# A change to a kernel

A Trainium2 kernel in Tile. Each change is traced through the code before it is run; then its result is given, and at the end why.

## The inputs

The reference program's inputs, by name, type and shape:

~~~text
x: float32 [3327, 256]
adj: float32 [3327, 3327]
L0_gnn_W: float32 [256, 256]
L0_gnn_b: float32 [256]
L1_gnn_W_proj: float32 [256, 256]
L1_gnn_b_proj: float32 [256]
L1_gnn_W_gcn: float32 [256, 256]
L1_gnn_b_gcn: float32 [256]
L2_gnn_W: float32 [256, 256]
L3_gnn_W1: float32 [64, 256]
L3_gnn_W2: float32 [64, 64]
L3_gnn_W3: float32 [64, 256]
L3_gnn_U1: float32 [2, 256, 256]
L3_gnn_U2: float32 [2, 256, 256]
L3_gnn_ln_g: float32 [256]
L3_gnn_ln_b: float32 [256]
~~~

## The kernel

This version passes the check below. Parts that the changes do not touch are left out, as marked.

~~~python
import functools
import itertools
import math
from contextlib import ExitStack, nullcontext
import concourse.bass as bass
import concourse.tile as tile
from concourse import mybir
from concourse.masks import make_identity
from concourse._compat import with_exitstack
F32 = mybir.dt.float32
I32 = mybir.dt.int32
I16 = mybir.dt.int16
# ... lines 13 to 18 left out
N = 3327
D = 256
DA = 64
P = 128
T = 26
NP = T * P
LAST = N - (T - 1) * P
LAST_ROWS = slice(0, LAST // 16 * 16), slice(LAST // 16 * 16, LAST)
NC = D // P
H = T // 2
# ... lines 29 to 37 left out
PIECE = 6
TOPK = 700
TOP_P = 0.9
EPS = 1e-5
# ... lines 42 to 72 left out
):
    nc = tc.nc
    const = ctx.enter_context(tc.tile_pool(name="const", bufs=1))
    nodes = ctx.enter_context(tc.tile_pool(name="nodes", bufs=2))
    keys = ctx.enter_context(tc.tile_pool(name="keys", bufs=1))
    slabs = ctx.enter_context(tc.tile_pool(name="slabs", bufs=6))
    ps_tr = ctx.enter_context(tc.tile_pool(name="ps_tr", bufs=2, space=PSUM))
    ps_acc = ctx.enter_context(tc.tile_pool(name="ps_acc", bufs=2, space=PSUM))
    ps_row = ctx.enter_context(tc.tile_pool(name="ps_row", bufs=2, space=PSUM))
    dram = ctx.enter_context(tc.tile_pool(name="dram", bufs=1, space=bass.MemoryType.DRAM))
    ident = const.tile([P, P], F32, name="ident")
# ... lines 84 to 105 left out
    def rsqrt(dst, src, eps=None):
        if eps is not None:
            nc.gpsimd.tensor_scalar(dst, src, eps, None, ALU.add)
            src = dst
        return nc.gpsimd.tensor_tensor(dst, src, minus_half[:, : dst.shape[1]], ALU.pow)
# ... lines 111 to 113 left out
    z_dram = dram.tile([P, T, D], F32, name="z_dram")
# ... lines 115 to 117 left out
    rinv = const.tile([P, T], F32, name="rinv")
# ... lines 119 to 123 left out
    def new_acc(name):
        return ps_acc.tile([P, 512], F32, tag="acc", name=name)
    def one_bank(name):
        return ps_row.tile([P, 2, 512], F32, tag="row", name=name)[:, 0, :]
# ... lines 128 to 135 left out
    def run(steps, at=None):
        for k in steps:
            for what in (at or {}).get(k, ()):
                what()
    def merged(*plans):
        out = {}
        for p in plans:
            for k, v in p.items():
                out.setdefault(k, []).extend(v)
        return out
    last_copied, last_turned, last_exp, last_found, last_scaled, last_key = ([] for _ in range(6))
    def slab_tile(name):
        return slabs.tile([P, PIECE, P], F32, tag="slab", name=name)
# ... lines 149 to 175 left out
        width = rhs.shape[2]
# ... lines 177 to 187 left out
        acc = new_acc()
# ... lines 189 to 199 left out
            made.append(ps_acc.tile([P, 512], F32, tag="acc", name=f"acc_{name}"))
            return made[0]
        for _ in rows_times_steps(acc, e, rhs, pool, name):
# ... lines 203 to 227 left out
        acc = bank(f"pkq_{name}")
# ... lines 229 to 237 left out
        at = slice(m * P, m * P + n)
# ... lines 239 to 251 left out
    def layers_0_to_2(again):
        tag = "b" if again else "a"
        lctx = ExitStack()
        xp = lctx.enter_context(tc.tile_pool(name=f"xp{tag}", bufs=1))
        work = lctx.enter_context(tc.tile_pool(name=f"work{tag}", bufs=2))
        small = lctx.enter_context(tc.tile_pool(name=f"small{tag}", bufs=3))
# ... lines 258 to 284 left out
        ts = xp.tile([P, 4, H, P + 1], F32, name=f"ts{tag}")
        def open_raw():
            return lctx.enter_context(tc.tile_pool(name=f"raw{tag}", bufs=2 if again else 3))
        class Nodes:
            def __init__(self, name, half=P):
                self.tile = new_nodes(name)
                self.rows = self.tile[:, :, :D]
                self.parts = self.tile[:, :, : 2 * half].rearrange(
                    "p (i k) (j f) -> p i k j f", i=2, j=2
                )
# ... lines 295 to 298 left out
            def block(self, i, j, k, n):
                return self.parts[:, i, k, j, :n]
# ... lines 301 to 311 left out
            return ps_acc.tile([P, 512], F32, tag="acc", name=name)
        roots = []
        def measured(name, x2):
            st = small.tile([P, 2, 6], F32, tag="st", name=f"st_{name}")
            mv = small.tile([P, 2, 2], F32, tag="mv", name=f"mv_{name}")
# ... lines 317 to 323 left out
        def normed(name, x2, dst, mv, r, split=False):
# ... lines 325 to 359 left out
            def __init__(self, layer, p, rhs, x2):
                self.layer, self.p, self.rhs = layer, p, rhs
                self.pool = work, "xT", 2
                self.bank = bank
                self.name = f"{tag}{layer}_{p}"
                self.x2 = x2
                if layer:
                    self.measure()
                    self.apply()
                of_first = [self.hidden_turned, self.second] if again else [self.hidden]
                self.stages = [self.turn, *{0: [self.plain], 1: of_first, 3: [self.keys]}[layer]]
# ... lines 371 to 434 left out
        class Feed:
            def __init__(self, layer, order, load_x, change=None, count=None, keep=(), many=lambda p: 1):
                self.layer, self.order, self.load_x, self.many = layer, order, load_x, many
                self.change, self.count, self.keep, self.made = change, count, keep, []
                self.quads, self.ready, self.x2, self.done = {}, {}, {}, [0, 0]
                self.to_count, self.to_add = None, {}
# ... lines 441 to 469 left out
            def adding(self, p, c):
# ... lines 471 to 488 left out
                last = nc.vector.tensor_tensor(s4, a12, s2, ALU.subtract)
# ... lines 490 to 522 left out
            def store(self, n):
                while self.made and self.made[0][0] <= n:
                    _, dst, src = self.made.pop(0)
                    with tc.issue_after(self.loaded.ins):
                        nc.sync.dma_start(dst, src)
        PLACE = {1: (0, 0), 2: (0, P + 1), 5: (0, 2 * P + 2), 4: (1, 3 * P), 7: (1, P), 3: (1, 2 * P), 6: (1, 0)}
        class Product:
            def __init__(self, layer, p, rhs, feed, width=P):
                self.p, self.rhs, self.feed, self.width = p, rhs, feed, width
                self.name = f"{tag}{layer}_{p}"
                self.acc = ps_row.tile([P, 2, 512], F32, tag="row", name=f"acc_{self.name}")
                self.n = 0
            def steps(self, c, first, last):
                quads = dict(zip((1, 2, 3, 4, 5, 6, 7), self.feed.ready[self.p, c]))
                for n, (g, at) in PLACE.items():
                    wide = self.width if n in (1, 2, 5) else P
                    for k in range(first, last):
                        if n in (4, 5, 6, 7):
                            t = ts[:, {5: 0, 6: 1, 7: 2, 4: 3}[n], k, :wide]
                        else:
                            i, j = {1: (0, 0), 2: (1, 0), 3: (1, 1)}[n]
                            t = self.rhs.block(i, j, k, wide)
                        nc.tensor.matmul(
                            self.acc[:, g, at : at + wide], quads[n][:, k - CUTS[c][0], :], t,
                            start=(k == 0 and n in (1, 4)), stop=(k == H - 1 and n in (5, 6)),
                            skip_group_check=True,
                        )
                        yield self.n
                        self.n += 1
# ... lines 552 to 572 left out
        def products(rhs, feed, finish, pair_after, following, counted, begin):
            todo, pair = [], None
            for p in range(H):
# ... lines 576 to 594 left out
                with tc.high_priority() if p == H - 1 else nullcontext():
                    finish(p, x2, y, p3)
                    pair = pair_after(p, x2)
# ... lines 598 to 601 left out
        class Double:
            def __init__(self, layer, p, rhs, feed, w):
                self.p, self.rhs, self.feed, self.w = p, rhs, feed, w
                self.many = min(2, H - p)
                self.width = self.many * P
                self.name = f"{tag}{layer}_{p}"
                accs = [
                    ps_row.tile([P, 2, 512], F32, tag="row", name=f"acc_{self.name}_{i}") for i in range(2)
                ]
                self.acc = {
                    n: accs[b // 2][:, b % 2, i * self.width : (i + 1) * self.width]
                    for n, (b, i) in {2: (0, 0), 1: (0, 1), 4: (1, 0), 5: (1, 1), 6: (2, 0), 3: (2, 1), 7: (3, 0)}.items()
                }
                self.banks = [accs[0][:, b, : 2 * self.width] for b in range(2)]
                self.n = 0
            def steps(self, c, first, last):
                quads = dict(zip((1, 2, 3, 4, 5, 6, 7), self.feed.ready[self.p, c]))
                for n in (1, 2, 5, 4, 6, 3, 7):
                    slab = by_tile(quads[n], self.many)
                    for k in range(first, last):
                        if n in (4, 5, 6, 7):
                            t = ts[:, {5: 0, 6: 1, 7: 2, 4: 3}[n], k, :P]
                        else:
                            i, j = {1: (0, 0), 2: (1, 0), 3: (1, 1)}[n]
                            t = self.rhs.block(i, j, k, P)
                        nc.tensor.matmul(
                            self.acc[n], t, slab[:, :, k - cuts(self.many)[c][0], :],
                            start=(k == 0 and n in (1, 5, 6, 7)), stop=(k == H - 1 and n in (2, 4, 3, 7)),
                            skip_group_check=True,
                        )
                        yield self.n
                        self.n += 1
            def result(self):
                def both(x):
                    return x.to_broadcast([P, 2, self.width])
# ... lines 637 to 700 left out
                lambda name: ps_row.tile([P, 2, 512], F32, tag="row", name=name)[:, 0, :],
# ... lines 702 to 712 left out
        def counter(i):
# ... lines 714 to 731 left out
            def done(p, many=1):
                m = p + i * H
                pc = bank(f"pc_{m}")
                s = sums.pop(p)
                for t in range(many):
                    nc.tensor.matmul(pc[:, t : t + 1], s[:, t, 0, :], ones, start=True, stop=True)
                with tc.high_priority():
                    nc.vector.tensor_copy(counts[:, m : m + many], pc[:, :many])
# ... lines 740 to 892 left out
        else:
# ... lines 894 to 901 left out
            with tc.tile_pool(name="tk", bufs=2) as tk, tc.tile_pool(name="tk1", bufs=1) as tk1:
# ... lines 903 to 926 left out
                        above = small.tile([P, 1], F32, tag="above", name=f"tk_above_{m}")
# ... lines 928 to 941 left out
        h3 = Nodes(f"h3{tag}")
# ... lines 943 to 952 left out
    def layer_3(again, h3, kT0, ksum0, left):
        tag = "b" if again else "a"
        only_exp_and_ln()
        with ExitStack() as lctx:
            big, ep, w3, sm3 = (
                lctx.enter_context(tc.tile_pool(name=f"{n}{tag}", bufs=b))
# ... lines 959 to 961 left out
    def layer_3_in(again, tag, big, ep, w3, sm3, h3, kT0, ksum0, left):
# ... lines 963 to 965 left out
        ts = new_ts(0)
# ... lines 967 to 973 left out
        gs, bs = u1s[:, 0, 0, :], u1s[:, 0, 1, :]
# ... lines 975 to 1007 left out
                    pl = ps_row.tile([P, 2, 512], F32, tag="row", name=f"pl_{name}_{c}")
# ... lines 1009 to 1029 left out
        def exp_of_logits(step, m, kT, e, parts, name=""):
# ... lines 1031 to 1033 left out
        def search_steps(step, m, e, parts, st, dens, alone, last):
            name = f"{tag}{step}_{m}"
            def s(tag, width=1):
                bufs = (6 if tag == "den" else 2) if width < 32 else 1
                return sm3.tile([P, width], F32, tag=tag, name=f"{tag}_{name}", bufs=bufs)
# ... lines 1039 to 1110 left out
        def new_state(step):
            return {
                k: sm3.tile([P, T], F32, tag=f"all_{k}", name=f"all_{k}_{step}", bufs=1)
# ... lines 1114 to 1116 left out
        def failed(step, st):
# ... lines 1118 to 1133 left out
            for k in range(LEVELS + 1):
                f = sm3.tile([1, n], F32, tag=f"flags{k}", name=f"flags{k}_{step}", bufs=1)
# ... lines 1136 to 1139 left out
                levels.append(f)
                n //= 3
            return levels
        def propagated_steps(acc, step, m, xf):
            order = [k for k in range(T) if k % H < H - 1] + [H - 1, T - 1]
            for n, k in enumerate(order):
                j = n % PIECE
                if not j:
                    piece = order[n : n + PIECE]
                    s, at = slab_tile(f"slab3{tag}_{step}_{m}_{n}"), 0
                    for a, b in runs(piece):
                        nc.sync.dma_start(s[:, at : at + b - a, :], adj_t[m, :, a:b, :])
                        at += b - a
                    if m in piece:
                        x = s[:, piece.index(m), :]
                        nc.gpsimd.tensor_tensor(x, x, ident, ALU.add)
# ... lines 1156 to 1167 stand in the diff
            t1, t2, t3, t4 = (ts[:, n, a:b, :] for n in range(4))
            yield nc.vector.tensor_tensor(t1, part(0, 1), part(0, 0), ALU.subtract)
            yield nc.vector.tensor_tensor(t2, part(1, 1), t1, ALU.subtract)
            yield nc.vector.tensor_tensor(t4, part(1, 0), t2, ALU.subtract)
            yield nc.vector.tensor_tensor(t3, part(1, 1), part(0, 1), ALU.subtract)
        def combine(h, ts, a, b):
            run(combining(h, ts, a, b))
        def slab_source(n, p, q, a, b):
            if n in (1, 2, 4):
                i, j = {1: (0, 0), 2: (0, 1), 4: (1, 1)}[n]
                return adj_t[p + i * H : q + i * H, :, j * H + a : j * H + b, :].rearrange("t p k m -> p t k m")
            return s_dram[:, p:q, {5: 0, 6: 1, 7: 2, 3: 3}[n], a:b, :]
        def load_slab(dst, n, p, q, a, b):
            loaded = nc.sync.dma_start(dst, slab_source(n, p, q, a, b))
            if n in (1, 4, 5, 7):
                for t in range(p, q):
                    if a <= t < b and (n in (1, 4) or (t, t) in KEPT_FIRST):
                        x = dst[:, t - p, t - a, :]
                        added.append(nc.gpsimd.tensor_tensor(x, x, ident, ALU.add))
            return loaded
        def right_half(h, ts, n, k):
            if n in (1, 2, 3):
                i, j = {1: (0, 0), 2: (1, 0), 3: (1, 1)}[n]
                return h[:, i * H + k, j * P : (j + 1) * P]
            return ts[:, {5: 0, 6: 1, 7: 2, 4: 3}[n], k, :]
        class Pieces:
            def load(self, phase, s):
                units = self.units(phase)
                per = PIECE // self.many
                x, at = slab_tile(f"slab3{tag}_{self.name}_{phase}_{s}"), 0
                for n, group in itertools.groupby(units[s * per : (s + 1) * per], lambda u: u[0]):
                    for a, b in runs(k for _, k in group):
                        size = self.many * (b - a)
                        part = x[:, at : at + size, :].rearrange("p (t k) m -> p t k m", t=self.many)
                        self.loaded = load_slab(part, n, self.p, self.p + self.many, a, b)
                        for k in range(a, b):
                            self.slabs[phase, n, k] = part[:, :, k - a, :]
                        at += size
            def block(self, phase, at):
                n, k = self.units(phase)[at]
                if (phase, n, k) not in self.slabs:
                    self.load(phase, at // (PIECE // self.many))
                return self.slabs[phase, n, k]
        class FirstPropagation(Pieces):
            def __init__(self, d):
                self.d, self.p = d, 2 * d
# ... lines 1214 to 1220 stand in the diff
                    super().load(phase, s)
            def units(self, phase):
                units = [(n, k) for n in self.phases[phase] for k in range(H)]
                if not self.d and not phase:
                    units.sort(key=lambda u: u[1] == H - 1)
                return units
            def steps(self, phase):
                units = self.units(phase)
                place = {n: i for i, n in enumerate((2, 1, 4, 5) if self.many == 1 and not phase else
                                                    {1: (2, 1), 5: (4, 5)}.get(units[0][0], self.phases[phase]))}
                self.acc = new_acc(f"f{self.name}_{phase}")
# ... lines 1232 to 1238 stand in the diff
            def keep(self, phase):
                def both(x):
                    return x.to_broadcast([P, 2, self.width])
                ns, width = self.phases[phase], self.width
                with tc.high_priority():
                    for k in range(0, len(ns), 2) if ns[0] == 1 or ns[0] == 5 else ():
                        y = w3.tile([P, 2, 2 * P], F32, tag="xf", name=f"y_{self.name}_{phase}_{k}", bufs=3)[:, :, :width]
                        self.ys.append(y)
                        nc.scalar.copy(
                            y, self.acc[:, k * width : (k + 2) * width].rearrange("p (n f) -> p n f", n=2)
                        )
                    for n in ns if ns[0] in (3, 6, 7) else ():
                        (y0, y1), b = (*self.ys, None)[:2], self.acc[:, self.at[n]].rearrange("p (n f) -> p n f", n=1)
                        if n == 6:
                            nc.vector.tensor_tensor(y0[:, 0:1, :], y0[:, 0:1, :], y0[:, 1:2, :], ALU.add)
                            nc.vector.tensor_tensor(y0[:, 1:2, :], y0[:, 1:2, :], b, ALU.add)
                        if n == 6 and y1 is not None:
                            nc.vector.tensor_tensor(y1, y1, both(y0[:, 1:2, :]), ALU.add)
                        elif n == 3:
                            nc.vector.tensor_tensor(y0[:, 1:2, :], y1[:, 1:2, :], b, ALU.add)
                        elif n == 7:
                            nc.vector.tensor_tensor(y1, y1, both(b), ALU.add)
                    if phase and self.phases[phase - 1] == (6,):
# ... lines 1262 to 1314 stand in the diff
                with tc.high_priority():
                    self.xT = transposed(self.xa, w3, f"a_{self.name}")
            def node(self):
                add_nodes(kT1, ksum1, self.xT, self.m, f"1_{self.name}", one_bank)
            def values(self):
                m = self.m
                acc = one_bank(f"u2_{self.name}")
                for c in range(NC):
                    nc.tensor.matmul(
                        acc, self.xT[:, c, :], u2s[:, c].rearrange("p s e -> p (s e)"),
                        start=(c == 0), stop=(c == NC - 1),
                    )
                z = w3.tile([P, D], F32, tag="z", name=f"z0_{self.name}")
                with tc.high_priority():
                    nc.scalar.copy(vs[:, m, :], acc[:, D:])
                    nc.vector.tensor_tensor(z, acc[:, :D], h3[:, m, :], ALU.add)
                nc.sync.dma_start(z_dram[:, m, :], z)
        class PropagationOfFirstStep:
            def __init__(self, m, yT):
                self.m, self.yT = m, yT
            def sums(self):
                m, acc = self.m, one_bank(f"u1_{self.m}")
                for c in range(NC):
                    nc.tensor.matmul(
                        acc, self.yT[:, c, :], u1s[:, c].rearrange("p s e -> p (s e)"),
                        start=(c == 0), stop=(c == NC - 1),
                    )
                rows = w3.tile([P, 2, D], F32, tag="rows", name=f"u1_{m}", bufs=1)
                own = fs[0][:, m, :] if m % H == H - 1 else None
                by = rinv[:, m : m + 1]
                with tc.high_priority():
                    if own is None:
                        nc.scalar.activation(rows.rearrange("p s e -> p (s e)"), acc, AF.Copy, scale=by)
                    else:
                        nc.scalar.activation(own, acc[:, D:], AF.Copy, scale=by)
                        nc.scalar.activation(rows[:, 0, :], acc[:, :D], AF.Copy, scale=by)
                if own is None:
# ... lines 1352 to 1360 stand in the diff
            return x3, u
        def finish3(m, y, rows, name, behind=None, of_pair=None):
            z = w3.tile([P, D], F32, tag="z", name=f"z1_{name}")
            with tc.issue_after(behind.ins) if behind else nullcontext():
                nc.sync.dma_start(z, z_dram[:, m, :])
                x3, u = of_pair or (x[:, 0, :] for x in shares(name, (0, m)))
            nc.gpsimd.tensor_tensor(z, z, u, ALU.add)
            nc.gpsimd.tensor_tensor(z, z, y, ALU.add)
            with tc.high_priority():
                nc.vector.scalar_tensor_tensor(z, rows, rinv[:, m : m + 1], z, ALU.mult, ALU.add)
            st = sm3.tile([P, 6], F32, tag="st3", name=f"st3_{name}")
            nc.vector.bn_stats(st, z)
            mv3 = sm3.tile([P, 2], F32, tag="mv3", name=f"mv3_{name}")
            nc.vector.bn_aggr(mv3, st)
            r = sm3.tile([P, 1], F32, tag="r3", name=f"r3_{name}")
            rsqrt(r, mv3[:, 1:2], EPS)
            if m % H == H - 1:
                nc.gpsimd.tensor_tensor(x3, x3, bs, ALU.add)
                nc.vector.scalar_tensor_tensor(z, z, mv3[:, 0:1], gs, ALU.subtract, ALU.mult)
                nc.vector.scalar_tensor_tensor(z, z, r, x3, ALU.mult, ALU.add)
            else:
                nc.vector.tensor_scalar(z, z, mv3[:, 0:1], r, ALU.subtract, ALU.mult)
                nc.gpsimd.tensor_tensor(z, z, gs, ALU.mult)
                nc.gpsimd.tensor_tensor(z, z, bs, ALU.add)
                nc.gpsimd.tensor_tensor(z, z, x3, ALU.add)
            def store():
                for r in (slice(0, P),) if m < T - 1 else LAST_ROWS:
# ... lines 1388 to 1447 stand in the diff
        def mass(e, t, s):
            nc.vector.scalar_tensor_tensor(junk, e, t, e, ALU.is_ge, ALU.mult, accum_out=s)
# ... lines 1450 to 1456 stand in the diff
                for c in range(NC):
                    nc.tensor.matmul(
                        acc[:, i * P : (i + 1) * P], kq[:, c, i : i + 2].rearrange("p i e -> p (i e)"),
                        xT[:, c, :], start=(c == 0), stop=(c == NC - 1),
                    )
            for i in range(2):
                r = DA * (1 - i)
                nc.scalar.copy(q[r : r + DA, :], acc[r : r + DA, i * P : (i + 1) * P])
            return q
        def redone(step, m, kT, name, evict, scratch):
            e = scratch(f"e_{name}")
            run(logits_steps(kT, queries(step, m, name), e, name, evict))
            return e
        spare = []
        def keep_of_equal(e, t, target, s, name):
            above, tied, n = s("above3"), s("tied3"), s("equal3")
            rank, eq = spare[-1].bitcast(I16)[:, :NP], junk
# ... lines 1474 to 1477 left out
            nc.vector.tensor_tensor(missing, target, above, ALU.subtract)
# ... lines 1479 to 1519 left out
        def if_failed(step, flags, st, kT, then, scratch, at_last):
            def inside(level, i, gen):
# ... lines 1522 to 1524 left out
                with tc.If(n > 0):
                    if level:
                        with tc.tile_pool(name=f"gen{step}", bufs=1) if not gen else nullcontext(gen) as g:
                            for k in range(3):
                                inside(level - 1, 3 * i + k, g)
                        if level == LEVELS:
                            at_last()
                    else:
                        e, den, bad = by_least(step, i, kT, gen, st, scratch)
                        then(i, e, den, f"t{i}")
                        n_bad = nc.values_load(bad)
                        with tc.If(n_bad > 0):
                            then(i, *general(step, i, kT, gen, scratch), f"g{i}")
            inside(LEVELS, 0, None)
        AHEAD = 3
# ... lines 1540 to 1546 stand in the diff
                made[m] = scores(step, m, kT)
                return made[m][2]
            def find(step, m, st):
                return search_steps(step, m, *made[m][:2], st, dens, m == 0, m == T - 1)
            def passes(finder, begun=False):
                if finder is None:
                    return {}
                with tc.issue_after(last_turned[-1].ins) if begun else nullcontext():
                    next(finder)
                def one_more():
                    with tc.issue_after(last_turned[-1].ins):
                        next(finder, None)
                return {0: [one_more], 2: [one_more], 3: [lambda: next(finder, None)]}
            def passes_apart(step, finder, begun=False):
                if finder is None:
                    return {}, {}
                first = passes(finder, begun)[0]
                def second():
                    with tc.issue_after((last_copied if step == 0 else last_scaled)[-1].ins):
# ... lines 1566 to 1568 left out
            firsts, fs = {}, []
            def products_of(n):
                return (OF_LAST_DOUBLE if n // 4 == DOUBLES - 1 else OF_DOUBLE)[n % 4]
            def propagate_first(n, at):
                d, phase = divmod(n, 4)
                x = firsts.setdefault(d, FirstPropagation(d)) if d not in firsts else firsts[d]
                units = len(x.units(phase))
# ... lines 1576 to 1580 left out
            class Rows:
                def __init__(self, step, values):
                    self.step, self.values, self.begun = step, values, {}
                def begin(self, m):
                    if m < T:
                        name = f"a{self.step}_{m}"
                        accs = []
# ... lines 1588 to 1590 left out
                        steps = rows_times_steps(acc, made.pop(m)[0], self.values, w3, name)
                        next(steps)
                        self.begun[m] = steps, accs
                def finish(self, m, at=None):
                    steps, accs = self.begun.pop(m)
# ... lines 1596 to 1626 left out
            rows = Rows(0, h3)
# ... lines 1628 to 1630 left out
            for m in range(T):
                interleaved = m + AHEAD < T and m not in APART
                begun = m > 0 and alone
                plan, later = passes_apart(0, finder, begun) if interleaved else (passes(finder, begun), {})
                plan = merged(plan, left_over)
                if props:
                    plan = merged(plan, {4: [props.pop(0).sums]})
                if m + AHEAD < T and not interleaved:
                    plan = merged(plan, {4: [lambda: next(prepare(0, m + AHEAD, kT0))]})
                alone = not interleaved and m != T - 3 and m + 1 < T
                if alone:
                    plan = merged(plan, {5: [lambda: rows.begin(m + 1)]})
                a = AttentionOfFirstStep(m, rows.finish(m, plan), dens.pop(m), f"{m}")
                if interleaved:
                    left_over = {}
                    steps, n = prepare(0, m + AHEAD, kT0), next(propagated)
                    at = (4, 14, 18, 24, 22) if len(products_of(n)) == 1 else (3, 10, 15, 18, 20)
                    what = a.turn, lambda: next(steps), a.node, a.values, lambda: rows.begin(m + 1)
# ... lines 1649 to 1666 left out
            steps = prepare(1, 0, kT1)
# ... lines 1668 to 1691 left out
        with tc.manual_schedule(engines=PE_ALONE):
            st1 = new_state("1")
            run(find(1, 0, st1))
            firsts[DOUBLES - 1].keep(3)
            due = [p.sums for p in props]
            props.clear()
            second = find(1, ORDER[1], st1)
            def passes_of_second():
                with tc.issue_after(last_exp[-1].ins):
# ... lines 1701 to 1705 left out
            plan = {1: [due[2]], 9: [due[3]]}
            propagate_first(T - 1, merged(whole_run(prepare(1, ORDER[2], kT1), 4), plan))
            run(second)
            finder = find(1, ORDER[2], st1)
            fs.append(new_nodes(f"fs{tag}")[:, :, :D])
            for k in range(0, T, H):
                for a, b in ((k, k + 6), (k + 6, k + H - 1)):
                    nc.scalar.dma_start(fs[0][:, a:b, :], u_dram[:, a:b, 1, :])
            firsts[DOUBLES].keep(1)
            def propagate_second(m, at):
                acc = new_acc(f"f1_{m}")
                run(propagated_steps(acc, 1, m, fs[0]), at)
# ... lines 1718 to 1724 stand in the diff
                plan, later = passes_apart(1, finder) if ahead else (passes(finder), {})
                if i == 0:
                    p, q = props
                    plan, of_next = {4: plan[0]}, {6: [p.sums], 12: [q.sums]}
                acc = rows.finish(m, plan)
                ys[m] = attention_of_second_step(m, acc, dens.pop(m), f"{m}")
                plan = whole_run(prepare(1, ahead, kT1), 7) if ahead else {}
                if i + 1 < T:
                    plan = merged(plan, {20: [lambda: rows.begin(ORDER[i + 1])]}, later)
                else:
                    def last_flags():
                        flags1.extend(failed("1", st1))
                        if not again:
                            nc.vector.scalar_tensor_tensor(
                                redo, most1, float(TOPK), flags0[LEVELS], ALU.is_gt, ALU.add
                            )
                            nc.vector.tensor_tensor(redo, redo, flags1[LEVELS], ALU.add)
                    plan = {4: [last_flags]}
                if i == 0:
                    plan = merged(plan, of_next)
                if i == 1:
# ... lines 1746 to 1783 stand in the diff
        def redo_second(m, e, den, name):
            y = attention_of_second_step(m, rows_times(e, vs, w3, f"a1_{name}"), den, name)
            finish3(m, y, propagate_second(m, {})[:, :D], name)()
        if again:
            spare.append(ep.tile([P, NP], F32, tag="e", name=f"spare{tag}"))
            if_failed(
                1, flags1, st1, kT1, redo_second, lambda name: ep.tile([P, NP], F32, tag="e", name=name), lambda: None
            )
    def all_layers(again):
        with tc.manual_schedule(engines=PE_ALONE):
            lctx, h3, kT0, ksum0, left = layers_0_to_2(again)
            lctx.close()
            if not again:
                nc.vector.tensor_reduce(most, counts, AX.X, ALU.max)
                pm = one_bank("pm")
                nc.tensor.transpose(pm[:1, :P], most, ident)
                nc.vector.tensor_reduce(most1, pm[:1, :P], AX.X, ALU.max)
        layer_3(again, h3, kT0, ksum0, left)
# ... lines 1802 to 1808 left out
def kernel(**inputs):
# ... lines 1810 to 1838 left out
    for name, v in given.items():
        v = _np.ascontiguousarray(v)
        arrays[f"in_{name}_dram"] = v
        args.append(
            nc.dram_tensor(f"in_{name}_dram", v.shape, _mybir.dt.from_np(v.dtype), kind="ExternalInput").ap()
        )
    args.append(nc.dram_tensor("out_0_dram", (N, D), _mybir.dt.float32, kind="ExternalOutput").ap())
# ... lines 1846 to 1849 left out
~~~

## The check

Each version is built for the chip and then run in the instruction-level simulator with its race detector on. The run must end, and the outputs must be finite and agree with the reference within bounds. A version can fail by a data race, a semaphore race, a deadlock, NaN or inf, wrong values, a read of memory that it has not written, or a refusal by the build. The simulator fills memory that was never written with NaN and refuses most reads of bytes that still belong to an earlier tile. Tile gives a tile its slot at its first write; tiles of one tag take their slots in the order in which the code first writes them, while other ready work may be reordered; a deadlock over slots is found when the kernel is built. The race detector takes semaphore waits and drains, with what follows from them, as order. Queue order serves between TensorE's matmuls and transposes, except in the row-tile case below; on another engine it does not order a compute instruction's write after an earlier compute instruction's read, whatever the distance. It also counts as data races, when nothing orders them, two engines on one PSUM bank and 32-partition quadrant, reads included; two matmuls from different row tiles of one tiling mode into one bank and quadrant; and two Pool instructions in which different Q7 cores both read or both write the same 16 partitions, the cores being counted from each operand's start partition. A wait on an engine's compute instruction covers its earlier compute instructions. Most reads of SBUF or PSUM bytes last written under another tensor's name are refused, padding included.

## Change 1, to the kernel above

~~~diff
--- before.py
+++ after.py
@@ -1156,12 +1156,10 @@
                 nc.tensor.matmul(acc[:, :D], s[:, j, :], xf[:, k, :], start=(n == 0), stop=(n == T - 1))
                 yield n
         added = []
-        PHASES = (1, 2, 5, 4), (6, 7, 3)
         OF_DOUBLE = (1, 2), (5, 4), (6, 3), (7,)
         OF_LAST_DOUBLE = (1, 2), (6,), (5, 4), (3, 7)
         OF_SINGLE = (1, 2, 5, 4), (6, 3, 7)
         DOUBLES = H // 2
-        PLACE3 = {2: (0, 0), 1: (0, 1), 4: (0, 2), 5: (0, 3), 6: (1, 0), 7: (1, 1), 3: (1, 2)}
         def combining(h, ts, a, b):
             def part(i, j):
                 return h[:, i * H + a : i * H + b, j * P : (j + 1) * P]
@@ -1214,7 +1212,7 @@
                 self.many = min(2, H - self.p)
                 self.width = self.many * P
                 self.phases = OF_SINGLE if self.many == 1 else OF_LAST_DOUBLE if d == DOUBLES - 1 else OF_DOUBLE
-                self.slabs, self.ys = {}, []
+                self.slabs, self.ys, self.h = {}, [], h3
                 self.name = f"0{tag}_{d}"
             def load(self, phase, s):
                 with tc.issue_after(slabs_behind[-1].ins) if slabs_behind else nullcontext():
@@ -1232,7 +1230,7 @@
                 self.at = {n: slice(c * self.width, (c + 1) * self.width) for n, c in place.items()}
                 for at, (n, k) in enumerate(units):
                     nc.tensor.matmul(
-                        self.acc[:, self.at[n]], right_half(h3, ts, n, k), self.block(phase, at),
+                        self.acc[:, self.at[n]], right_half(self.h, ts, n, k), self.block(phase, at),
                         start=not at, stop=at == len(units) - 1, skip_group_check=True,
                     )
                     yield at
@@ -1262,53 +1260,45 @@
                         y0, y1 = self.ys
                         nc.vector.tensor_tensor(y1, y1, both(y0[:, 1:2, :]), ALU.add)
                 if phase == len(self.phases) - 1:
-                    for i, y in enumerate(self.ys):
-                        for t in range(self.many):
-                            props.append(PropagationOfFirstStep(self.p + t + i * H, y[:, :, t * P : (t + 1) * P]))
-        class PropagatedPair(Pieces):
-            def __init__(self, step, p, h, ts):
-                self.step, self.p, self.h, self.ts = step, p, h, ts
-                self.accs, self.slabs, self.name = {}, {}, f"{step}{tag}_{p}"
-                self.last, self.many = p == H - 1, 1
-            def units(self, phase):
-                return [(n, k) for n in PHASES[phase] for k in range(H)]
+                    self.done()
+            def done(self):
+                for i, y in enumerate(self.ys):
+                    for t in range(self.many):
+                        props.append(PropagationOfFirstStep(self.p + t + i * H, y[:, :, t * P : (t + 1) * P]))
+        class SecondPropagation(FirstPropagation):
+            def __init__(self, d):
+                super().__init__(d)
+                self.p, self.many, self.width, self.phases = 2 * d + 1, 2, 2 * P, OF_DOUBLE
+                self.h, self.name = fs[0], f"1{tag}_{d}"
+                self.last = d == DOUBLES - 1
+            def tiles(self, i):
+                return [self.p + t + i * H for t in range(2)]
+            def done(self):
+                pass
             def steps(self, phase):
+                if not self.last or phase < len(self.phases) - 1:
+                    yield from super().steps(phase)
+                    return
                 units = self.units(phase)
-                place = {**PLACE3, 3: (2, 0)} if self.last else PLACE3
-                last = {place[n][0]: (n, k) for n, k in units}
-                for at, (n, k) in enumerate(units):
-                    bank, c = place[n]
-                    start = bank not in self.accs
-                    if start:
-                        self.accs[bank] = new_acc(f"f{self.name}_{bank}")
-                    nc.tensor.matmul(
-                        self.accs[bank][:, c * P : (c + 1) * P], self.block(phase, at)[:, 0, :],
-                        right_half(self.h, self.ts, n, k),
-                        start=start, stop=last[bank] == (n, k), skip_group_check=True,
-                    )
-                    yield at
-            def half(self):
-                self.y = w3.tile([P, 4, P], F32, tag="xf", name=f"xf_{self.name}", bufs=3)
-                with tc.high_priority():
-                    nc.scalar.copy(self.y.rearrange("p n f -> p (n f)"), self.accs[0])
-            def whole(self):
-                y, b = self.y, self.accs[1].rearrange("p (n f) -> p n f", f=P)
-                def both(x):
-                    return x.to_broadcast([P, 2, P])
-                with tc.high_priority():
-                    nc.vector.tensor_tensor(y[:, 0, :], y[:, 0, :], y[:, 1, :], ALU.add)
-                    nc.vector.tensor_tensor(y[:, 1, :], y[:, 1, :], b[:, 0, :], ALU.add)
-                    nc.vector.tensor_tensor(y[:, 2:4, :], y[:, 2:4, :], both(y[:, 1:2, :]), ALU.add)
-                    if self.last:
-                        nc.vector.tensor_copy(y[:, 1, :], y[:, 3, :])
-                    else:
-                        nc.vector.tensor_tensor(y[:, 1, :], y[:, 3, :], b[:, 2, :], ALU.add)
-                    nc.vector.tensor_tensor(y[:, 2:4, :], y[:, 2:4, :], both(b[:, 1:2, :]), ALU.add)
-                return y.rearrange("p (i j) f -> p i (j f)", i=2)
+                self.sevens = [new_acc(f"f{self.name}_7")[:, :P], new_acc(f"f{self.name}_8")[:, :P]]
+                for t, acc in enumerate(self.sevens):
+                    for at, (n, k) in enumerate(units):
+                        nc.tensor.matmul(
+                            acc, self.block(phase, at)[:, t, :], right_half(self.h, ts, n, k),
+                            start=not at, stop=at == len(units) - 1,
+                        )
+                        yield t * len(units) + at
+            def turned(self, i):
+                acc = one_bank(f"ft{self.name}_{i}")
+                for t in range(2):
+                    for j in range(NC):
+                        at = t * D + j * P
+                        nc.tensor.transpose(acc[:, at : at + P], self.ys[i][:, j, t * P : (t + 1) * P], ident)
+                return [acc[:, t * D : (t + 1) * D] for t in range(2)]
         class AttentionOfFirstStep:
             def __init__(self, m, acc, den, name):
                 self.m, self.name = m, name
-                self.xa = w3.tile([P, D], F32, tag="xa", name=f"xa_{name}")
+                self.xa = w3.tile([P, D], F32, tag="xa", name=f"xa_{name}", bufs=4)
                 with tc.high_priority():
                     nc.scalar.activation(self.xa, acc[:, :D], AF.Copy, scale=den)
             def turn(self):
@@ -1352,9 +1342,12 @@
                     nc.sync.dma_start(u_dram[:, m], rows)
                 else:
                     nc.sync.dma_start(u_dram[:, m, 0, :], rows[:, 0, :])
-        def shares(name, *loads):
-            x3 = w3.tile([P, 2, D], F32, tag="rows", name=f"x3_{name}", bufs=1)
-            u = w3.tile([P, 2, D], F32, tag="xf", name=f"u_{name}", bufs=3)
+        def shares(name, *loads, room=None):
+            if room is None:
+                x3 = w3.tile([P, 2, D], F32, tag="rows", name=f"x3_{name}", bufs=1)
+                u = w3.tile([P, 2, D], F32, tag="xf", name=f"u_{name}", bufs=3)
+            else:
+                x3, u = (room[:, n * D : (n + 2) * D].rearrange("p (t d) -> p t d", t=2) for n in (2, 4))
             for i, m in loads:
                 nc.sync.dma_start(u[:, i, :], u_dram[:, m, 0, :])
                 nc.sync.dma_start(x3[:, i, :], x3_dram[:, m, :])
@@ -1388,60 +1381,62 @@
                     nc.sync.dma_start(out[m * P + r.start : m * P + r.stop, :], z[r, :])
             return store
         ys, stores = {}, []
-        def finish_last(m, y, rows, acc, name, behind, x3, u):
-            z = w3.tile([P, D], F32, tag="z", name=f"z1_{name}")
-            with tc.issue_after(behind.ins):
-                nc.sync.dma_start(z, z_dram[:, m, :])
-            nc.gpsimd.tensor_tensor(z, z, u, ALU.add)
-            nc.gpsimd.tensor_tensor(z, z, y, ALU.add)
-            nc.gpsimd.tensor_tensor(x3, x3, bs, ALU.add)
+        def finish_two(prop, i, room=None):
+            ms, name = prop.tiles(i), f"{prop.name}_{i}"
+            zs = []
+            with tc.issue_after(prop.loaded.ins):
+                for t, m in enumerate(ms):
+                    zs.append(
+                        w3.tile([P, D], F32, tag="z", name=f"z1_{m}") if room is None else room[:, t * D : (t + 1) * D]
+                    )
+                    nc.sync.dma_start(zs[-1], z_dram[:, m, :])
+                x3s, us = shares(name, *enumerate(ms), room=room)
+            for t, m in enumerate(ms):
+                nc.gpsimd.tensor_tensor(zs[t], zs[t], us[:, t, :], ALU.add)
+                nc.gpsimd.tensor_tensor(zs[t], zs[t], ys.pop(m), ALU.add)
             st = sm3.tile([P, 2, 6], F32, tag="st3", name=f"st3_{name}")
-            mv3 = sm3.tile([P, 2], F32, tag="mv3", name=f"mv3_{name}")
-            r = sm3.tile([P, 1], F32, tag="r3", name=f"r3_{name}")
-            by = rinv[:, m : m + 1]
-            with tc.high_priority():
-                nc.vector.scalar_tensor_tensor(z, rows, by, z, ALU.mult, ALU.add)
-                nc.vector.bn_stats(st[:, 0, :], z[:, :P])
-                nc.vector.scalar_tensor_tensor(z[:, P:], acc, by, z[:, P:], ALU.mult, ALU.add)
-                nc.vector.bn_stats(st[:, 1, :], z[:, P:])
-                nc.vector.bn_aggr(mv3, st)
-                nc.vector.tensor_scalar(r, mv3[:, 1:2], EPS, None, ALU.add)
-            rsqrt(r, r)
-            nc.vector.scalar_tensor_tensor(z, z, mv3[:, 0:1], gs, ALU.subtract, ALU.mult)
-            nc.vector.scalar_tensor_tensor(z, z, r, x3, ALU.mult, ALU.add)
-            nc.sync.dma_start(out[m * P : (m + 1) * P, :], z)
-        def finish_pair(p, both, pair):
-            st = sm3.tile([P, 2, 6], F32, tag="st3", name=f"st3_{p}")
-            mv3 = sm3.tile([P, 2, 2], F32, tag="mv3", name=f"mv3_{p}")
-            r = sm3.tile([P, 2], F32, tag="r3", name=f"r3_{p}")
-            zs = []
-            with tc.issue_after(pair.loaded.ins):
-                for i in range(2):
-                    zs.append(w3.tile([P, D], F32, tag="z", name=f"z1_{p + i * H}"))
-                    nc.sync.dma_start(zs[i], z_dram[:, p + i * H, :])
-                x3s, us = shares(f"{p}", (0, p), (1, p + H))
-            for i in range(2):
-                nc.gpsimd.tensor_tensor(zs[i], zs[i], us[:, i, :], ALU.add)
-                nc.gpsimd.tensor_tensor(zs[i], zs[i], ys.pop(p + i * H), ALU.add)
-            for i in range(2):
-                m = p + i * H
-                with tc.high_priority():
-                    nc.vector.scalar_tensor_tensor(zs[i], both[:, i, :], rinv[:, m : m + 1], zs[i], ALU.mult, ALU.add)
-            for i in range(2):
-                nc.vector.bn_stats(st[:, i, :], zs[i])
-                nc.vector.bn_aggr(mv3[:, i, :], st[:, i, :])
-            rsqrt(r, mv3[:, :, 1], EPS)
-            for i in range(2):
-                z, x3, m = zs[i], x3s[:, i, :], p + i * H
-                nc.vector.tensor_scalar(z, z, mv3[:, i, 0:1], r[:, i : i + 1], ALU.subtract, ALU.mult)
-                nc.gpsimd.tensor_tensor(z, z, gs, ALU.mult)
-                nc.gpsimd.tensor_tensor(z, z, bs, ALU.add)
-                nc.gpsimd.tensor_tensor(z, z, x3, ALU.add)
-                def store(m=m, z=z):
-                    nc.sync.dma_start(out[m * P : (m + 1) * P, :], z)
-                stores.append(store)
+            mv3 = sm3.tile([P, 2, 2], F32, tag="mv3", name=f"mv3_{name}")
+            r = sm3.tile([P, 2], F32, tag="r3", name=f"r3_{name}")
+            def rows():
+                for t, (m, row) in enumerate(zip(ms, prop.turned(i))):
+                    with tc.high_priority():
+                        nc.vector.scalar_tensor_tensor(zs[t], row, rinv[:, m : m + 1], zs[t], ALU.mult, ALU.add)
+            def store(m, z):
+                for at in (slice(0, P),) if m < T - 1 else LAST_ROWS:
+                    nc.sync.dma_start(out[m * P + at.start : m * P + at.stop, :], z[at, :])
+            def norms():
+                for t in range(2):
+                    nc.vector.bn_stats(st[:, t, :], zs[t])
+                    nc.vector.bn_aggr(mv3[:, t, :], st[:, t, :])
+                rsqrt(r, mv3[:, :, 1], EPS)
+                for t, m in enumerate(ms):
+                    z, x3 = zs[t], x3s[:, t, :]
+                    nc.vector.tensor_scalar(z, z, mv3[:, t, 0:1], r[:, t : t + 1], ALU.subtract, ALU.mult)
+                    nc.gpsimd.tensor_tensor(z, z, gs, ALU.mult)
+                    nc.gpsimd.tensor_tensor(z, z, bs, ALU.add)
+                    nc.gpsimd.tensor_tensor(z, z, x3, ALU.add)
+                    stores.append(functools.partial(store, m, z))
+            def end():
+                for t in range(2):
+                    nc.gpsimd.tensor_tensor(x3s[:, t, :], x3s[:, t, :], bs, ALU.add)
+                for t, m in enumerate(ms):
+                    z, seven = zs[t], prop.sevens[t].rearrange("p (n f) -> p n f", n=1).to_broadcast([P, 2, P])
+                    mv, by = mv3[:, t, :], r[:, t : t + 1]
+                    with tc.high_priority():
+                        halves_of_z = z.rearrange("p (n f) -> p n f", n=2)
+                        nc.vector.scalar_tensor_tensor(
+                            halves_of_z, seven, rinv[:, m : m + 1], halves_of_z, ALU.mult, ALU.add
+                        )
+                        nc.vector.bn_stats(st[:, t, :], z)
+                        nc.vector.bn_aggr(mv, st[:, t, :])
+                        nc.vector.tensor_scalar(by, mv[:, 1:2], EPS, None, ALU.add)
+                    rsqrt(by, by)
+                    nc.vector.scalar_tensor_tensor(z, z, mv[:, 0:1], gs, ALU.subtract, ALU.mult)
+                    nc.vector.scalar_tensor_tensor(z, z, by, x3s[:, t, :], ALU.mult, ALU.add)
+                    store(m, z)
+            return rows, norms, end
         def attention_of_second_step(m, acc, den, name):
-            y = w3.tile([P, D], F32, tag="xa", name=f"y_{name}")
+            y = w3.tile([P, D], F32, tag="xa", name=f"y_{name}", bufs=4)
             with tc.high_priority():
                 last_scaled.append(nc.scalar.activation(y, acc[:, :D], AF.Copy, scale=den))
             return y
@@ -1450,7 +1445,7 @@
         def queries(step, m, name):
             if step:
                 return qT[:, m * P : (m + 1) * P]
-            q = w3.tile([P, D], F32, tag="xa", name=f"q_{name}")[:, :P]
+            q = w3.tile([P, D], F32, tag="xa", name=f"q_{name}", bufs=4)[:, :P]
             xT = transposed(h3[:, m, :], w3, f"q_{name}")
             acc = one_bank(f"q_{name}")
             for i in range(2):
@@ -1540,7 +1535,7 @@
         EARLY = 4
         LATE = 4
         APART = (2, 6, 11, 16, 21)
-        ORDER = [p + i * H for p in range(H) for i in range(2)]
+        ORDER = [0, H] + [p + t + i * H for p in range(1, H, 2) for i in range(2) for t in range(2)]
         with tc.manual_schedule(engines=PE_ALONE):
             st0, made, dens, props = new_state("0"), {}, {}, []
             def prepare(step, m, kT):
@@ -1718,7 +1713,7 @@
                 return acc
             rows = Rows(1, vs)
             rows.begin(0)
-            flags1 = []
+            flags1, waiting = [], []
             ts = new_ts(1)
             for i, m in enumerate(ORDER):
                 ahead = ORDER[i + AHEAD] if i + AHEAD < T else None
@@ -1746,38 +1741,39 @@
                     with tc.issue_after(last_found[-1].ins):
                         for c in CUTS:
                             combine(fs[0], ts, *c)
-                p, phase = m % H, m // H
-                if p == 0:
+                if i < 2:
                     acc = propagate_second(m, plan)
                     if i == 0:
                         nc.sync.dma_start(gs, ln_g.partition_broadcast(P))
                         nc.sync.dma_start(bs, ln_b.partition_broadcast(P))
                     finish3(m, ys.pop(m), acc[:, :D], f"{m}")()
                 else:
+                    d, phase = divmod(i - 2, 4)
                     if not phase:
-                        pair = PropagatedPair(1, p, fs[0], ts)
-                        def stores_of_last():
-                            with tc.issue_after(pair.loaded.ins):
+                        prop = SecondPropagation(d)
+                        def stores_of_last(prop):
+                            with tc.issue_after(prop.loaded.ins):
                                 while stores:
                                     stores.pop(0)()
-                        plan = merged(plan, {22: [stores_of_last]})
-                    units = H * len(PHASES[phase])
-                    run(pair.steps(phase), {k * units // T: v for k, v in plan.items()})
-                    if not phase:
-                        pair.half()
-                        loaded = pair.loaded
+                    if phase % 2 == 0:
+                        plan = merged(plan, {22: [functools.partial(stores_of_last, prop)]})
+                    if waiting:
+                        plan = merged(plan, {8: [waiting.pop(0)]})
+                    last = i + 1 == T
+                    units = len(prop.units(phase)) * (2 if last else 1)
+                    if last:
+                        ends = finish_two(prop, 1, ep.tile([P, NP], F32, tag="e", name=f"room{tag}"))
+                        plan = merged(plan, {12: [ends[0]]})
+                    run(prop.steps(phase), {int(k * units // T): v for k, v in plan.items()})
+                    if last:
+                        ends[2]()
                     else:
-                        both = pair.whole()
-                        if pair.last:
-                            with tc.issue_after(loaded.ins):
-                                x3s, us = shares(f"{p}", (1, m), (0, p))
-                            finish3(m, ys.pop(m), both[:, 1, :], f"{m}", loaded, (x3s[:, 1, :], us[:, 1, :]))()
-                            finish_last(
-                                p, ys.pop(p), both[:, 0, :], pair.accs[2][:, :P], f"{p}", loaded,
-                                x3s[:, 0, :], us[:, 0, :],
-                            )
-                        else:
-                            finish_pair(p, both, pair)
+                        prop.keep(phase)
+                        if phase >= 2:
+                            def finished(prop, i):
+                                for what in finish_two(prop, i)[:2]:
+                                    what()
+                            waiting.append(functools.partial(finished, prop, phase - 2))
                 finder = find(1, ahead, st1) if ahead else None
             for store in stores:
                 store()
~~~

### Trace

1. The hunks in order.
 - PHASES and PLACE3 go.
 - FirstPropagation gets `self.h`, used in `right_half(self.h, ts, n, k)`, and its tail becomes `done()`.
 - PropagatedPair is replaced by SecondPropagation: two tiles per half, tags "slab", "acc", "xf", "row".
 - Tag "xa" gets `bufs=4` at three sites.
 - `shares` gets `room`.
 - finish_last and finish_pair become finish_two (tags "z", "rows", "xf", "st3", "mv3", "r3", or one "e" tile).
 - ORDER changes. The loop over ORDER gets `waiting`, a new plan mapping and four phases per d.

2. Indices. DOUBLES = 6 and `self.p = 2 * d + 1` give p = 1, 3, ..., 11, so p + t covers 1 to 12 and, with H = 13, 14 to 25. ORDER is 0, 13, then 1, 2, 14, 15, then 3, 4, 16, 17, up to 11, 12, 24, 25. That is 26 entries, each once. `divmod(i - 2, 4)` gives d = 0..5, phases 0..3. ORDER[0], [1] and [2] are 0, 13 and 1 as before, and the last is still 25, so `m == 0` and `m == T - 1` in find keep their places.

3. Algebra. Phase (1, 2) places 2 at column 0 and 1 at 1; phase (5, 4) places 4 then 5. So y0 = (M2, M1) and y1 = (M4, M5). Phase (6, 3) does y0[0] += y0[1], y0[1] += M6, y1 += y0[1], y0[1] = y1[1] + M3. Phase (7,) adds M7 to both halves of y1. The removed `whole` computed exactly these sums. The clause for `self.phases[phase - 1] == (6,)` does not apply to OF_DOUBLE. y0 is complete after phase 2 and y1 after phase 3, which agrees with `phase >= 2` and index `phase - 2`.

4. Orientation. The matmul puts h on the stationary side, so the output is features by nodes, width 256. `turned` transposes `self.ys[i][:, j, t * P : (t + 1) * P]` to columns t * 256 + j * 128, filling 512 fp32, one bank. Each transpose overwrites its own columns and nothing accumulates there, so cleared has_written bits do no harm. The `scalar_tensor_tensor` reads one PSUM tensor input (row), with SBUF z and rinv, which VectorE may do.

5. Operands. `self.h = fs[0]` is taken at i = 2. fs tiles 0..11 and 13..24 come from the u_dram loads, and 12 and 25 from `sums` at i = 0, places 6 and 12. `combine(fs[0], ts, ...)` is issued at i = 1. The closure `ts` is by then `new_ts(1)`. All writers come before the first read.

6. Slabs. many = 2 gives 3 units per slab. The last phase 3 walks 13 units twice, and `(phase, n, k) not in self.slabs` makes the second walk reuse them. ceil(13 / 3) = 5 slabs stay live, within bufs=6. Does the second walk need an evicted slab? No later slab is loaded in between, so it closes.

7. PSUM "acc", two slots. A phase takes one; the next `rows.finish` takes the other; `keep` frees the first and the activation of the next attention frees the second. In the last iteration two sevens fit after phase 2's keep and the final activation. Each seven has its own bank with start on its first matmul.

8. Tag "xa", four slots. At phase 3 the live ys are p, p+1, p+13 and p+14. At place 8 of phase 3, finish_two(prop, 0) pops the first two; at phase 0 of the next d, finish_two(prop, 1) pops the others. The fifth y, in that phase 0, needs y_p, already consumed in phase 3. The seventh, in phase 2, needs y_{p+13}, consumed in phase 0. With fewer than four this would block, at least until the add of finish_two(prop, 0) has read y_p; four are given.

9. Tag "xf", three slots: y0, y1, then u in phase 3. u for i = 1 takes a slot freed by the earlier u or by `turned(0)`. The next y0 follows after phase 0's run, and the next y1 after `turned(1)`. No holder waits for a later writer. Tag "rows" with bufs=1: the second x3 waits for the last add of the first finish, whose TensorE transposes lie in the earlier phase. No cycle.

10. Tag "z" is the narrow one. finish(0, d) writes two z at phase 3; finish(1, d) writes two more at phase 0 place 8; the stores of the first two are written only at place 22 of that phase 0. The pool's count is left out. If it is two, is there a cycle? The new z loads wait for the older stores. Those stores wait for `prop.loaded` at place 22, the slab of units 21 to 23, slab index 7. With six slots it needs index 1, read by matmuls 3 to 5, which precede place 8. TensorE may stall on a "row" bank meanwhile, since the transposed rows wait for z, but slab 7 does not need TensorE past unit 5. The store is ready work and may pass the blocked load. The chain ends, at the cost of a stall.

11. Plan mapping. `{int(k * units // T): v ...}` overwrites on equal keys. With 26 units it is the identity, and in the last iteration units is 13 * 2 = 26. Phase 3 for d < 5 has 13 units, so k becomes k // 2. Known entries: waiting 8 to 4, rows.begin 20 to 10, and the start 7 of whole_run to 3. These are distinct. The keys of whole_run and of `later` stand in left-out lines; a pair such as 20 and 21 would lose an action. Nothing printed shows such a pair, so this stays possible.

12. The last iteration. `finish_two(prop, 1, room)` runs after `ys[25]` is set, and prop.loaded is set by phase 2. room holds z at columns 0..511, x3 at 512..1023, u at 1024..1535, all inside NP = 3328 and all loaded by DMA before use. `ends[0]` at 12 adds y1 without M7, and `end` adds rinv * seven to both halves, which is the missing M7. finish(0, 5) runs at place 8 and its stores go out in the final loop. `store` uses LAST_ROWS for m = 25.

13. Legality. The broadcast [P, 2, P] of seven is one PSUM input against SBUF z. rsqrt on `by` runs on SBUF for GpSimd. No Pool operand is in PSUM. All these operands start at partition 0, so Pool cores keep the same partitions. Tile orders the new accesses through its dependencies. "xa" grows by a few KiB at most if its default was two; the total cannot be formed here.

14. Weighing. No certain fault was found. Riskiest is the "z" reuse at place 8 of phase 0, closed by slab 7 needing only matmuls 3 to 5 and by stores being free to pass the blocked load. Below it come colliding plan keys in a 13-unit phase, and SBUF space. The forecast is that the version passes, with a deadlock or build refusal as the remaining risk.

Verdict before the run: it passes the check (chance of passing: 70 in 100).

### Result

The version passed the check.

## Why change 1 passed

A near version deadlocked:

~~~text
DeadlockException: Deadlock detected!
Tile z1_11_20344 (needed by I-20345, InstDMACopy from kernel.py::1387) is waiting for a slot of tag 'z' of pool 'w3a' (bufs=2); all of that tag's slots are held by z1_24_20289, z1_25_20291.
Tile x3_1a_5_0_20348 (needed by I-20351, InstDMACopy from kernel.py::1350) is waiting for a slot of tag 'rows' of pool 'w3a' (bufs=1); all of that tag's slots are held by x3_1a_5_1_20293.
If the tiles on a line above must be live at the same time, raise bufs= for their tag or give some of them another tag.
  line 1837, in kernel: with _tile.TileContext(nc) as tc:
~~~

From that version to this one (the hunks that bear on the fault; 3 others are left out):

~~~diff
--- before.py
+++ after.py
@@ -1758,5 +1763,5 @@
                     units = len(prop.units(phase)) * (2 if last else 1)
                     if last:
-                        ends = finish_two(prop, 1)
+                        ends = finish_two(prop, 1, ep.tile([P, NP], F32, tag="e", name=f"room{tag}"))
                         plan = merged(plan, {12: [ends[0]]})
                     run(prop.steps(phase), {int(k * units // T): v for k, v in plan.items()})
~~~

The place that could most easily have broken is the last trip. `ends = finish_two(prop, 1, ep.tile(...))` runs before `run(prop.steps(phase), ...)`, so its loads for tiles 24 and 25 are written before those of tiles 11 and 12, which `finish_two(prop, 0)` writes at place 8. Yet 24 and 25 are released only by `ends[2]()`, after the run.

In the near version both calls used tag "z". The message gives bufs=2, with both slots held by z1_24 and z1_25 while z1_11 waits. x3_1a_5_0 waits likewise for the single "rows" slot, held by x3_1a_5_1.

The wait likely closes into a cycle as follows; the message names only the slots. `end` first writes its "st3" tile after that of tiles 11 and 12, which cannot be written without z1_11.

Here `room` holds z, x3 and u of the last two tiles in one "e" tile (columns 0 to 1535), so "z" and "rows" stay free for 11 and 12. Whether this edit alone suffices is not run. The deciding rule, slots given at first write and in code order within a tag, comes from the stated check.

On a chip. No chip run of this version is shown, and a pass in the simulator leaves that open.

The trace in hindsight. The forecast was right. Step 12 came closest: it placed `room` and checked its columns, but treated it as storage only. It did not say that the call for tiles 24 and 25 comes before the one for 11 and 12, which is why `room` is needed. Step 14 named the "z" reuse of phase 0 as riskiest; the near version broke in the last trip instead. Step 10 guessed two "z" slots, and the message confirms bufs=2; the pass settles that its chain ends. Step 11 rested on left-out keys; the pass shows no loss that the check catches. Step 8's "With fewer than four this would block" is not run.

To carry over. When a change starts the loads of a later tile pair before those of an earlier pair in the same tag, check whether the later pair can be released without the earlier one; if it cannot, the two need separate slots.
